# A change to a kernel

A Trainium2 kernel in Tile. Each change is traced through the code before it is run; then its result is given, and at the end why.

## The inputs

From the reference program:

~~~python
kernel_name = 'mk_gnn_resnorm_d1_gnn_r8_82d4e1'
~~~

The reference program's inputs, by name, type and shape:

~~~text
x: float32 [12500, 128]
src: int32 [200000]
dst: int32 [200000]
edge_attr_42: float32 [200000, 42]
edge_weight: float32 [200000]
node_vec: float32 [12500]
L0_gnn_w_rel1: float32 [10, 128, 128]
L0_gnn_root1: float32 [128, 128]
L0_gnn_b1: float32 [128]
L0_gnn_w_rel2: float32 [10, 128, 128]
L0_gnn_root2: float32 [128, 128]
L0_gnn_b2: float32 [128]
~~~

## The kernel

This version passes the check below. Parts that the changes do not touch are left out, as marked.

~~~python
from contextlib import ExitStack
import concourse.bass as bass
import concourse.tile as tile
from concourse import bass_isa, mybir
from concourse.bass import ds
from concourse.masks import make_identity
from concourse._compat import with_exitstack
F32 = mybir.dt.float32
BF16 = mybir.dt.bfloat16
I32 = mybir.dt.int32
AF = mybir.ActivationFunctionType
ALU = mybir.AluOpType
AX = mybir.AxisListType
PSUM = bass.MemoryType.PSUM
# ... lines 15 to 17 left out
P = 128
NREL = 10
EMB = 16
RS = 32
WN = 12
KW = NREL * WN
WZ = 48
WMAX = 120
SPREAD = 128
G = 16
QB = 4
# ... lines 29 to 39 left out
YB = 512
RN = 2 * YB
RW = RN + WMAX
RT = 11
# ... lines 44 to 58 left out
def rgcn_resnorm_kernel(ctx: ExitStack, tc: tile.TileContext, x, src, dst, attr, w_rel1, root1, b1,
# ... lines 60 to 74 left out
    assert lap in starts
# ... lines 76 to 87 left out
    assert STEP * E == P * N and C == P and E % GT == 0 and 0 < HALF < P and NT % CT and parts[-1][1] > 1
    assert all(s % P == 0 for s in starts)
    assert all(done_after(k) * STEP + OFF < starts[k] + RN for k in range(NBLK) if done_after(k) < NT)
    assert all(N <= starts[k] + RN for k in range(NBLK) if done_after(k) == NT)
# ... lines 92 to 96 left out
    ER = RT * P
    assert NR <= P and T0 <= 2 * CT and ER < 2048 and 2048 * LOW <= 1 << 24
    epochs = []
    for k in range(K0, K1 + 1):
        r = max(0, -(-(QB * (finished_in(k) + READY) - T0) // RT))
        assert r < NR and (not epochs or epochs[-1][1] < r)
# ... lines 103 to 109 left out
    for k, a, b in rows_of:
        f = starts[k + 1] / N
        groups.append((a, b, min(ER, int(ER * (1 - f) + 4.25 * (ER * f * (1 - f)) ** 0.5) + 1), ER * (1 - f),
                       SIGMAS ** 2 * ER * f * (1 - f)))
        mean += [ER * (1 - f)] * (b - a)
        var += [ER * f * (1 - f)] * (b - a)
    cap_of = [cap for a, b, cap, *_ in groups for _ in range(a, b)]
    def extents(a, b, base):
        to, at = [], base
        for r in range(a, b):
            m, d = sum(mean[a:r]), (SIGMAS ** 2 * sum(var[a:r])) ** 0.5
            e, g = sum(mean[a:r + 1]), (SIGMAS ** 2 * sum(var[a:r + 1])) ** 0.5
            to.append((max(base, int(base + m - d) - 1), int(base + e + g) + 3))
        return to
# ... lines 124 to 129 left out
    def nodes_at(u, at):
        a, b = rows_at(u, at)
        return STEP * (T0 + RT * a) - OFF, min(N - 1, STEP * (T0 + RT * (b + 1)) + OFF + WN)
    sections, slots, extent = [], 0, [{}, {}]
# ... lines 134 to 146 left out
        slots = -(-slots // P) * P
# ... lines 148 to 150 left out
    def floor_of(t):
        return starts[sum(done_after(k) <= t for k in range(NBLK - 1))]
# ... lines 153 to 156 left out
    def width2(u):
        w = row_width(rows_at(u, extent[u >= UX])[1])
        assert w <= WMAX
# ... lines 160 to 175 left out
    gpool = fast.enter_context(tc.tile_pool(name="gpool", bufs=GB))
    dpool = fast.enter_context(tc.tile_pool(name="dpool", bufs=OB))
    first_layer = ExitStack()
    ps_z = first_layer.enter_context(tc.tile_pool(name="ps_z", bufs=5, space=PSUM))
# ... lines 180 to 190 left out
    def rows_from(to, a, c, left, n):
# ... lines 192 to 194 left out
        nc.sync.dma_start(to[:full, :n], bass.AP(a.tensor, a.offset + c * CE - left, [[P, full], [1, n]]))
        if last:
            m = n
            nc.sync.dma_start(to[full:p, :m], bass.AP(a.tensor, a.offset + E - P - left, [[P, 1], [1, m]]))
# ... lines 199 to 210 left out
        t0 = max(0, c * CT - shift)
# ... lines 212 to 216 left out
    def to_edges(to, at, c):
        pt, t0, p = at
        return early(c, nc.vector.tensor_copy(to[:, t0:t0 + p], pt[:, :p]))
# ... lines 220 to 251 left out
    nc.vector.tensor_scalar(riota, iota[:, :NREL], -1.0, float(NREL), op0=ALU.mult, op1=ALU.add)
    bank = ps_c.tile([P, YB], F32, name="bank")
    at = [0]
    def in_bank(n):
        at[0] += n
        assert at[0] <= YB
# ... lines 258 to 266 left out
    first = float(chunk_rows(NCH - 1) * P) - 0.5
# ... lines 268 to 283 left out
    def places():
# ... lines 285 to 289 left out
        for size in (YB, P):
# ... lines 291 to 294 left out
            if size == YB:
                early(0, nc.vector.tensor_scalar(lows, lows, float(YB // P), None, op0=ALU.mult))
        early(0, nc.vector.tensor_scalar(lows, lows, float(P), None, op0=ALU.mult))
        early(0, nc.vector.tensor_scalar(b_f, off, float(OFF), -float(OFF), op0=ALU.min, op1=ALU.max))
# ... lines 299 to 301 left out
        early(0, nc.vector.tensor_scalar(b_i, b_f, 0.0, float(N - 1), op0=ALU.max, op1=ALU.min))
        early(0, nc.vector.tensor_scalar(b_i, b_i, RN - 1, None, op0=ALU.bitwise_and))
        nc.vector.tensor_tensor(off, off, off, op=ALU.mult)
        nc.vector.tensor_scalar(off, off, float(OFF) ** 2 + 0.5, None, op0=ALU.is_gt)
# ... lines 306 to 311 left out
    some = keep.tile([P, 1], F32, name="some")
    def more(to, r, by):
        nc.vector.tensor_scalar(some, place, r - 0.5, float(by), op0=ALU.is_gt, op1=ALU.mult)
        nc.vector.tensor_tensor(to, to, some, op=ALU.add)
    def row_limits():
        nc.vector.memset(seen_below, float(starts[K0 + 1]))
        for i in range(3):
            nc.vector.memset(rooms[:, i:i + 1], float(groups[0][2 + i]))
# ... lines 320 to 329 left out
    def tile_limits():
        u = keep.tile([P, NC2], F32, name="u")
        for c in range(NC2):
            nc.vector.tensor_scalar(u[:, c:c + 1], place, float(c * P), None, op0=ALU.add)
# ... lines 334 to 336 left out
        for to, first in zip(reach_of, (low_of, high_of)):
            nc.vector.memset(to, 0.0)
            for i, t in enumerate(first):
                nc.vector.scalar_tensor_tensor(to, u, t - 0.5, to, op0=ALU.is_gt, op1=ALU.add)
# ... lines 341 to 344 left out
        for r, to in sections[1:]:
            more(first_of, r, to - was)
            was = to
        nc.vector.tensor_scalar(high, low, -1.0, float(16 * TOPN + 15), op0=ALU.mult, op1=ALU.add)
        a, b = reach_of
        nc.vector.tensor_scalar(a, a, -float(STEP * RT), float(TOPN - (STEP * T0 - OFF)), op0=ALU.mult, op1=ALU.add)
        nc.vector.tensor_scalar(b, b, float(STEP * RT), float(STEP * (T0 + RT) + OFF + WN), op0=ALU.mult, op1=ALU.add)
        nc.vector.tensor_scalar(b, b, float(N - 1), -1.0, op0=ALU.min, op1=ALU.mult)
        nc.vector.tensor_scalar(b, b, float(TOPN), None, op0=ALU.add)
# ... lines 354 to 366 left out
    def argmax(c, ty, v, p, n, pool, ri, top):
        early(c, nc.vector.tensor_reduce(top[:p], v, axis=AX.X, op=ALU.max))
        eq = pool.tile([P, n, NREL], F32, name="eq")
        nc.vector.tensor_tensor(eq[:p], v, top[:p, :, None].to_broadcast([p, n, NREL]), op=ALU.is_equal)
        nc.vector.tensor_tensor(eq[:p], eq[:p], ri[:p, None, :].to_broadcast([p, n, NREL]), op=ALU.mult)
        nc.vector.tensor_reduce(top[:p], eq[:p], axis=AX.X, op=ALU.max)
        nc.vector.tensor_scalar(ty, top[:p], -1.0, float(NREL), op0=ALU.mult, op1=ALU.add)
# ... lines 374 to 415 left out
    def keys_turned(c, got, d_f):
# ... lines 417 to 419 left out
        nc.vector.scalar_tensor_tensor(key[:p], got[1][:p], float(WN), key[:p], op0=ALU.mult, op1=ALU.add)
        return turned(key, c)
    def checked(c, d_f):
# ... lines 423 to 426 left out
        nc.vector.tensor_tensor(far[:p], d_f[:p, L + 1:], d_f[:p, :P], op=ALU.is_equal)
# ... lines 428 to 431 left out
        nc.vector.tensor_scalar(f[:p, 1:2], f[:p, 1:2], float(WN) - 0.5, None, op0=ALU.is_gt)
# ... lines 433 to 435 left out
        t0 = max(0, c * CT - 1)
# ... lines 437 to 439 left out
        t0, p, n = window_of(c)
# ... lines 441 to 447 left out
    def same(c, kh, d):
# ... lines 449 to 454 left out
        nc.vector.tensor_tensor(eq[:p], kpP[:p, None, :R].to_broadcast([p, DB, R]), fore, op=ALU.is_equal)
# ... lines 456 to 467 left out
        t0, p, n = window_of(c)
# ... lines 469 to 501 left out
        at = keys_turned(c, got, d_f)
# ... lines 503 to 515 left out
        held = [pc]
        del pc
        at = weights_turned(c, held)
# ... lines 519 to 548 left out
            nc.tensor.transpose(pt[:, t * P:t * P + h], xb[:h, t, :], ident[:h, :h])
        nc.scalar.activation(fT[:, :n], pt[:, :n], AF.Copy)
        return fT
    def summed(fT, k, l):
        n0, n, subs = block(k)
        po = ps_f.tile([P, YB], F32, name="pf")
        nc.tensor.matmul(po[:, :n], rsb[l], fT[:, :n], start=True, stop=False)
        nc.tensor.matmul(po[:, :n], ident, acc[:, n0:n0 + n], start=False, stop=True)
        return shifted(po, k, l)
    def shifted(po, k, l):
        n = block(k)[1]
        tail = {NBLK - 1: "e", NBLK - 2: "d"}.get(k, "")
        a = fin.tile([P, P if tail else YB], F32, name="a" + tail)
        nc.scalar.activation(a[:, :n], po[:, :n], AF.Identity if l else AF.Relu, bias=bsb[l])
        return a
    def block_rows(a, k, l):
        n0, n, subs = block(k)
        pr = ps_f.tile([P, 4, C], F32, name="pf")
        for t, h in subs:
            nc.tensor.transpose(pr[:h, t, :], a[:, t * P:t * P + h], ident)
        if not l:
            nc.sync.dma_start(hT[:, n0:n0 + n], a[:, :n])
            hb = fin.tile([P, 4, C], F32, name="hb")
            for p, s in spans(k):
                nc.scalar.activation(hb[:p, s], pr[:p, s], AF.Copy)
            rows_dma(hb, hD, k, True)
        return pr
    def spans(k):
        n = block(k)[1]
        return [(p, slice(a, b)) for p, a, b in ((P, 0, n // P), (n % P, n // P, -(-n // P))) if p and b > a]
    def normed(k, xb, pr):
        v = fin.tile([P, 4, C], F32, name="v")
        mv = small.tile([P, 4, 2], F32, name="mv")
        rstd = small.tile([P, 4], F32, name="rstd")
        _, n, subs = block(k)
        for p, s in spans(k):
            nc.vector.tensor_tensor(v[:p, s], pr[:p, s], xb[:p, s], op=ALU.add)
        for t, h in subs:
            st = small.tile([P, nc.vector.BN_STATS_DIM], F32, name="st")
            nc.vector.bn_stats(st[:h], v[:h, t, :])
            nc.vector.bn_aggr(mv[:h, t, :], st[:h])
        for p, s in spans(k):
            nc.scalar.activation(rstd[:p, s], mv[:p, s, 1], AF.Sqrt, bias=eps[:p])
            nc.vector.reciprocal(rstd[:p, s], rstd[:p, s])
        o = fin.tile([P, 4, C], F32, name="o")
        for t, h in subs:
            nc.vector.tensor_scalar(o[:h, t, :], v[:h, t, :], mv[:h, t, 0:1], rstd[:h, t:t + 1],
                                    op0=ALU.subtract, op1=ALU.mult)
        rows_dma(o, out, k, True)
    HELD = "clamped to a node on the chip"
    def cleared(l, k, h):
        n0, n, _ = block(k)
        o = n0 % RN
        H = NREL // 2
        nc.scalar.activation(cc[:, l, h * H:(h + 1) * H, o:o + n], zero[:, None, :n].to_broadcast([P, H, n]), AF.Copy)
    def folded(ls, k, w):
        if block(k)[0] % RN or not k:
            return
        s, e = cc[:, ls, :, :w], cc[:, ls, :, RN:RN + w]
        nc.vector.tensor_tensor(s, s, e, op=ALU.add)
        nc.vector.memset(e, 0.0)
    def projected(k, l, last, po=None, more=True, ring=None):
        n0, n, _ = block(k)
        o = n0 % RN
        if po is None:
            po = ps_f.tile([P, YB], F32, name="pf")
        for r in range(NREL if more else 0):
            nc.tensor.matmul(po[:, :n], wsb[l][:, r, :], cc[:, l if ring is None else ring, r, o:o + n],
                             start=(r == 0), stop=False)
        w, f = last
        nc.tensor.matmul(po[:, :n], w, f[:, :n], start=not more, stop=True)
        return po
    def stored(hb, b, k):
        rows_dma(hb, XH[b][:, C:], k, True)
    def gathered(g, j, table, idx, n):
        nc.gpsimd.indirect_dma_start(out=g[:, j * C:(j + n) * C], out_offset=None, in_=table,
                                     in_offset=bass.IndirectOffsetOnAxis(ap=idx, axis=0))
# ... lines 626 to 632 stand in the diff
        if w == WN:
# ... lines 634 to 642 stand in the diff
        lims = [(lo % RN, hi % RN) if lo // RN == hi // RN else (0, RN - 1) for lo, hi in lims]
        vals = nc.values_load_multi_w_load_instructions(
            row, engines=[DVE], min_val=min(a for a, _ in lims), max_val=max(b for _, b in lims),
            skip_runtime_bounds_check_because="clamped to these nodes on the chip")[1]
        return [nc.s_assert_within(v, a, b, skip_runtime_bounds_check_because="clamped to these nodes on the chip")
                for v, (a, b) in zip(vals, lims)]
    def sum_into(ls, zp, at, off, w, shift=0):
        m = NREL * w
        if ls.stop - ls.start == 2:
            s = cc[:, :, :, ds(off, w)]
            z = zp[:, at:at + 2 * m].rearrange("c (l r n) -> c l r n", r=NREL, n=w)
        else:
            s = cc[:, ls.start, :, shift:][:, :, ds(off, w)]
            z = zp[:, at:at + m].rearrange("c (r n) -> c r n", n=w)
        nc.vector.tensor_tensor(s, s, z, op=ALU.add)
    class Later:
        def __init__(self):
            self.due = []
        def at(self, t, f):
            self.due.append((t, f))
        def run(self, t):
            while True:
                now = [d for d in self.due if d[0] <= t]
                if not now:
                    return
                for d in now:
                    self.due.remove(d)
                    d[1](t)
        def job(self, t, g, unit):
            def step(t):
                wait = next(g, None)
                if wait is not None:
                    self.at(t + wait * unit, step)
            self.at(t, step)
    ALL, ONE, TWO = slice(0, 2), slice(0, 1), slice(1, 2)
    END = 1 << 30
    def table_rows(b, a):
        n = min(2 * YB, N - a)
        h = n // P * P
        nc.scalar.dma_start(XH[b][a:a + n, :C], x[a:a + n, :])
        if h:
            nc.scalar.dma_start(XH[b][a:a + h, C:].rearrange("(t p) c -> p t c", p=P),
                                zero[:, None, :C].to_broadcast([P, h // P, C]))
        if n - h:
            nc.scalar.dma_start(XH[b][a + h:a + n, C:], zero[:n - h, :C])
    def layer_1():
        todo = Later()
        done = 0
        zps, ohs, xbs, fTs = {}, {}, {}, {}
        offs, row = None, None
        big = [k for k in range(NBLK) if block(k)[1] == YB]
        def finish(k, t):
            if k < NBLK - 2:
                todo.run(END)
            if k not in fTs:
                xbs[k] = rows_in(k)
                fTs[k] = features_in(k, 0, xbs[k])
            u = QB if t < NT else 0
            folded(ALL, k, WN)
            po = [projected(k, 0, (rsb[0], fTs[k]))]
            both = starts[k + 1] > bounds(T0)[0] if k + 1 < NBLK else True
            reused = starts[k] + RN < N
            assert not reused or t + 7 * u <= (starts[k] + RN - OFF - WN) // STEP
            def rows_out(_):
                a = po.pop()
                a = fin_a.setdefault(k, shifted(a, k, 0))
                pr = ps_f.tile([P, 4, C], F32, name="pf")
                n0, n, subs = block(k)
                for i, h in subs:
                    nc.tensor.transpose(pr[:h, i, :], a[:, i * P:i * P + h], ident)
                po.append(pr)
            def rows_kept(_):
                pr = po.pop()
                hb = fin.tile([P, 4, C], F32, name="hb")
                for p, s in spans(k):
                    nc.scalar.activation(hb[:p, s], pr[:p, s], AF.Copy)
                rows_dma(hb, hD, k, True)
                if k <= K1:
                    first = 0 if k <= K0 else (k - K0) % 2
                    stored(hb, first, k)
                    if k < K1:
                        assert k <= K0 or t >= first_seen[k - 1]
                        when = t + 8 * QB if k < K0 else first_seen[k] + 2 * QB
                        todo_late.append((when, lambda t: stored(hb, 1 - first, k)))
            def second(_):
# ... lines 728 to 739 left out
            if k < NBLK - 1:
                todo.at(t + (9 if k >= NBLK - 3 else 3) * u, second)
                todo.at(t + (9 if k >= NBLK - 3 else 5) * u, second_kept)
            else:
                todo.run(t)
                todo.run(END)
                todo.at(t, second)
# ... lines 747 to 786 left out
        for p in range(-AHEAD, NPT + BEHIND):
            if p + AHEAD < NPT:
                t0, n = parts[p + AHEAD]
                ohs[p + AHEAD] = ones(keyE[:, t0:t0 + n], iotaP, n, WN)
            if 0 <= p + AHEAD - 1 < NPT:
                t0, n = parts[p + AHEAD - 1]
                for j in reversed(range(n)):
                    weighted(ohs[p + AHEAD - 1], j, KW, wE[:, t0 + j:t0 + j + 1])
# ... lines 795 to 797 left out
            if p < NPT:
                t0, n = parts[p]
                plain = t0 + n <= T0
                if not plain or p % 2 == 0:
                    g = gpool.tile([P, GQ * C], F32, name="g")
                slot = [p % 2 * QB + j if plain else 2 * j for j in range(n)]
# ... lines 804 to 810 left out
                made = (g, ohs.pop(p), slot)
# ... lines 812 to 814 left out
            def products(g, oh, slot):
                t0, n = parts[p]
                zps[p] = [ps_z.tile([P, YB], F32, name="zp") for _ in range(0, n, 2)]
                for j in range(n):
                    i = t0 + j
                    zp, a = zps[p][j // 2], j % 2 * 2 * KW
                    for l in (0, 1) if i >= T0 else (0,):
                        nc.tensor.matmul(zp[:, a + l * KW:a + (l + 1) * KW], g[:, (slot[j] + l) * C:(slot[j] + l + 1) * C],
                                         oh[:, j * KW:(j + 1) * KW], start=True, stop=True)
            def sums():
# ... lines 825 to 835 left out
                for j in range(n):
                    i = t0 + j
                    sum_into(ALL if i >= T0 else ONE, zps[q][j // 2], j % 2 * 2 * KW, offs[i % G], WN)
                del zps[q]
# ... lines 840 to 854 left out
        assert not todo_late and not jobs.due
# ... lines 856 to 882 left out
    ps_m = fast.enter_context(tc.tile_pool(name="ps_m", bufs=1, space=PSUM))
    ps_y = fast.enter_context(tc.tile_pool(name="ps_y", bufs=3, space=PSUM))
# ... lines 885 to 889 left out
    nc.vector.tensor_scalar(spread, columns[:, :NREL], float(SPREAD), None, op0=ALU.mult)
    mask = ps_m.tile([P, 3 * YB], I32, name="go")
    iotaM = mask[:, P + ER - KW:P + ER].bitcast(F32)
    nc.vector.tensor_copy(iotaM, columns[:, :KW])
    tables = {WN: iotaM}
    packed = comp.tile([P, -(-NT2 // P), 2 * P], F32, name="packed")
    def brought_together(ready, first):
        EW = P + ER
        spans_ = {}
        at = 0
        for name, m in (("A", EW), ("X", EW), ("Y", EW), ("K", ER), ("S", ER), ("V", ER), ("Z", P)):
# ... lines 901 to 904 left out
        skip = flat[:NR, at:at + ER // 2].bitcast(BF16)
        turn = flat[:, at + ER // 2:at + ER].bitcast(BF16)
        below = flat[:, EW + P:EW + P + ER // 2].bitcast(BF16)
        at += ER
        real = E - (NT - RT) * P
        nc.vector.memset(Si[:, real:], -1)
        for to, a, o in ((Si, src, 0), (A[:, P:], CN, 0), (K, KD, L)):
            whole = NR - 1 if to is Si else NR
            for r, n in ((0, NR // 16 * 16), (NR // 16 * 16, whole - NR // 16 * 16)):
                nc.sync.dma_start(to[r:r + n], bass.AP(a.tensor, a.offset + o + (T0 + r * RT) * P, [[ER, n], [1, ER]]))
            if whole < NR:
                nc.sync.dma_start(to[whole:NR, :real], bass.AP(a.tensor, a.offset + o + (NT - RT) * P, [[ER, 1], [1, real]]))
        tri, wide = flat[:, at:at + P], flat[:, at + P:at + P + NREL * WZ].rearrange("p (r n) -> p r n", n=WZ)
        assert at + P + NREL * WZ <= NREL * RW
        yield 1
        nc.vector.tensor_tensor(wide, spread[:, :, None].to_broadcast([P, NREL, WZ]),
                                columns[:, None, :WZ].to_broadcast([P, NREL, WZ]), op=ALU.add)
# ... lines 922 to 926 left out
        yield 1
        nc.scalar.activation(A[:, :P], zero[:NR, :P], AF.Copy)
        nc.scalar.activation(X[:, :P], zero[:NR, :P], AF.Copy)
        nc.scalar.activation(Y[:, :P], zero[:NR, :P], AF.Copy)
        none = iotaM[:NR, 0:1].to_broadcast([NR, ER])
        nc.vector.scalar_tensor_tensor(skip, Si, seen_below[:NR], none, op0=ALU.is_lt, op1=ALU.add)
        for a in range(0, RT, 4):
            pt = ps_f.tile([P, YB], F32, name="pf")
            n = min(RT - a, 4)
            for j in range(n):
                nc.tensor.matmul(pt[:, j * P:j * P + NR], skip[:, (a + j) * P:(a + j + 1) * P], identb[:NR, :NR],
                                 start=True, stop=True)
            for j in range(n):
                nc.scalar.activation(turn[:, (a + j) * P:(a + j) * P + NR], pt[:, j * P:j * P + NR], AF.Copy)
        nc.vector.scalar_tensor_tensor(V, Si, seen_below[:NR], none, op0=ALU.is_ge, op1=ALU.add)
        yield 1
        before = mask[:NR, :ER].bitcast(F32)
        for j in range(RT):
            for a in range(0, ER, YB):
                lo, hi = max(a, j * P), min(a + YB, ER)
                if lo < hi:
                    nc.tensor.matmul(before[:, lo:hi], turn[:, j * P:j * P + NR], below[:, lo - j * P:hi - j * P],
                                     start=(j == 0), stop=((j + 1) * P >= hi))
            if j in (1, 4):
                yield 1
        nc.vector.scalar_tensor_tensor(A[:, P:], Si, 128.0, A[:, P:], op0=ALU.mult, op1=ALU.add)
        nc.vector.scalar_tensor_tensor(K, K, low[:NR], none, op0=ALU.subtract, op1=ALU.max)
        f = comp.tile([P, 4], F32, name="fB")
        nc.vector.tensor_scalar(f[:NR, 0:1], before[:, ER - 1:], -1.0, float(ER), op0=ALU.mult, op1=ALU.add)
        nc.vector.tensor_tensor(f[:NR, 1:2], f[:NR, 0:1], rooms[:NR, 1:2], op=ALU.subtract)
        nc.vector.tensor_copy(f[:NR, 2:3], rooms[:NR, 2:3])
        po = ps_f.tile([P, YB], F32, name="pf")
        nc.tensor.matmul(po[:NR, :3], tri[:NR, :NR], f[:NR, :3], start=True, stop=True)
        nc.vector.scalar_tensor_tensor(before, before, float(LOW), K, op0=ALU.mult, op1=ALU.add)
        yield 1
        nc.vector.tensor_tensor(f[:NR, 1:3], f[:NR, 1:3], po[:NR, 1:3], op=ALU.add)
        nc.vector.tensor_tensor(f[:NR, 1:2], f[:NR, 1:2], f[:NR, 1:2], op=ALU.mult)
        nc.vector.tensor_tensor(f[:NR, 1:2], f[:NR, 1:2], f[:NR, 2:3], op=ALU.is_gt)
        nc.vector.tensor_tensor(fl[:NR], fl[:NR], f[:NR, 1:2], op=ALU.max)
        nc.vector.tensor_tensor(f[:NR, 2:3], f[:NR, 0:1], rooms[:NR, 0:1], op=ALU.is_gt)
        nc.vector.tensor_tensor(fl[:NR], fl[:NR], f[:NR, 2:3], op=ALU.max)
        start = comp.tile([P, 4], I32, name="start")
        nc.vector.tensor_tensor(start[:NR, 0:1], po[:NR, 0:1], first_of[:NR], op=ALU.add)
        nc.vector.tensor_scalar(start[:NR, 1:2], start[:NR, 0:1], P - 1, None, op0=ALU.bitwise_and)
        nc.vector.tensor_scalar(start[:NR, 2:3], start[:NR, 0:1], 7, None, op0=ALU.arith_shift_right)
        nc.vector.tensor_scalar(f[:NR, 2:3], start[:NR, 1:2], -float(LOW), float(P * LOW), op0=ALU.mult, op1=ALU.add)
        nc.vector.tensor_copy(f[:NR, 3:4], start[:NR, 2:3])
        d0, d1 = X.bitcast(I32), Y.bitcast(I32)
        nc.vector.scalar_tensor_tensor(d0[:, P:], before, f[:NR, 2:3], V, op0=ALU.add, op1=ALU.mult)
        yield 1
        go, gl = mask[:NR, :EW - KW], Z.bitcast(I32)
        assert 64 < KW < P
        for s in range(11):
            m = 1 << s
            l = P - m
            near = s < 7 and l < KW
            nc.vector.tensor_scalar(go, d0[:, KW:], LOW << s, None, op0=ALU.bitwise_and)
            if near:
                nc.vector.tensor_scalar(gl[:, l:KW], d0[:, l:KW], LOW << s, None, op0=ALU.bitwise_and)
                nc.vector.scalar_tensor_tensor(d1[:, l:KW], gl[:, l:KW], 0.5, d0[:, l:KW], op0=ALU.is_lt, op1=ALU.mult)
            elif s >= 7:
                nc.vector.tensor_copy(d1[:, :KW], d0[:, :KW])
            nc.vector.scalar_tensor_tensor(d1[:, KW:], go, 0.5, d0[:, KW:], op0=ALU.is_lt, op1=ALU.mult)
            yield 1
            c = max(m, KW)
            for to, a in ((d1, d0), (A, A)):
                if near:
                    nc.vector.copy_predicated(to[:, l - m:KW - m], gl[:, l:KW], a[:, l:KW])
                nc.vector.copy_predicated(to[:, c - m:EW - m], go[:, c - KW:], a[:, c:])
            d0, d1 = d1, d0
            yield 1
        far = 3 * EW
        v = flat[:NR, far:far + EW]
        for a, b, t in ((0, KW, gl[:, :KW]), (KW, EW, go)):
            q = t.bitcast(F32)
            nc.vector.tensor_scalar(t, d0[:, a:b], LOW - 1, None, op0=ALU.bitwise_and)
            nc.vector.tensor_scalar(q, t, -1.0, high[:NR], op0=ALU.mult, op1=ALU.add)
# ... lines 1004 to 1015 stand in the diff
        both = bass.AP(A.tensor, A.offset, [A.ap[0], [far, 2], [1, EW]])
        def put(i, c):
            u0, u1 = c * P, min(NT2, c * P + P) - 1
# ... lines 1019 to 1025 stand in the diff
            hot = hots[i % 2]
            nc.vector.tensor_tensor(hot[:, :m], columns[:NR, None, :].to_broadcast([NR, m, P]),
                                    qc[:NR, :m, None].to_broadcast([NR, m, P]), op=ALU.is_equal)
            pp = ps_f.tile([P, YB], F32, name="pf")
            for j in range(m):
                nc.tensor.matmul(pp[:p, :2 * P], hot[:, j, :p], both[:, :, j * P:(j + 1) * P], start=(j == 0), stop=(j == m - 1))
            nc.scalar.activation(packed[:p, c], pp[:p, :2 * P], AF.Copy)
        put(0, first[0])
        yield 1
        head = listed(first[0])
        for i, c in enumerate(first[1:]):
            put(i + 1, c)
            next(head, None)
            yield 1
        for _ in head:
            yield 1
        ready.add(first[0])
        for a in range(0, NREL * RW, YB):
            m = min(NREL * RW - a, YB)
            nc.scalar.activation(flat[:, a:a + m], zero[:, :m], AF.Copy)
            if a // YB % 8 == 7:
                yield 1
        ready.add("ring")
        for c in first[1:]:
            yield from listed(c)
            ready.add(c)
    def listed(c):
        u0 = c * P
        p = min(P, NT2 - u0)
        la, lk = packed[:, c, :P], packed[:, c, P:]
        li = comp.tile([P, P], I32, name="li")
        s_f = comp.tile([P, P], F32, name="bs_f")
        nc.vector.tensor_copy(li[:p], la[:p])
        si = comp.tile([P, P], I32, name="si")
        nc.vector.tensor_scalar(si[:p], li[:p], 7, None, op0=ALU.arith_shift_right)
        nc.vector.tensor_scalar(s_f[:p], si[:p], float(N - 1), None, op0=ALU.min)
        ps = ps_f.tile([P, YB], F32, name="pf")
        nc.tensor.transpose(ps[:, :p], s_f[:p], ident[:p, :p])
        ki = comp.tile([P, P], I32, name="ki")
        dn = comp.tile([P, P], F32, name="dn")
        nc.vector.tensor_copy(ki[:p], lk[:p])
        nc.vector.tensor_scalar(si[:p], ki[:p], 4, None, op0=ALU.arith_shift_right)
        b = comp.tile([P, 4], F32, name="bB")
        bi = comp.tile([P, 1], I32, name="biB")
        def by_tile(to, vals):
            nc.vector.memset(to, float(vals[0]))
            for i in range(1, p):
                if vals[i] != vals[i - 1]:
                    nc.vector.tensor_scalar(b[:, 3:4], place, i - 0.5, float(vals[i] - vals[i - 1]), op0=ALU.is_gt, op1=ALU.mult)
                    nc.vector.tensor_tensor(to, to, b[:, 3:4], op=ALU.add)
        nc.vector.tensor_reduce(b[:p, 0:1], si[:p], axis=AX.X, op=ALU.max)
        nc.vector.tensor_scalar(b[:p, 0:1], b[:p, 0:1], reach_of[1][:p, c:c + 1], reach_of[0][:p, c:c + 1],
                                op0=ALU.max, op1=ALU.min)
        nc.vector.tensor_scalar(bi[:p], b[:p, 0:1], -1.0, float(TOPN), op0=ALU.mult, op1=ALU.add)
        nc.vector.tensor_scalar(bi[:p], bi[:p], RN - 1, None, op0=ALU.bitwise_and)
        nc.scalar.dma_start(rowB[:, u0:u0 + p], bi[:p])
        nc.vector.tensor_scalar(ki[:p], ki[:p], 15, None, op0=ALU.bitwise_and)
        nc.vector.tensor_scalar(b[:p, 1:2], b[:p, 0:1], float(15 * SPREAD), None, op0=ALU.add)
        nc.vector.tensor_scalar(dn[:p], si[:p], -1.0, b[:p, 1:2], op0=ALU.mult, op1=ALU.add)
        key = comp.tile([P, P], F32, name="keyb")
        nc.vector.scalar_tensor_tensor(key[:p], ki[:p], -float(SPREAD), dn[:p], op0=ALU.mult, op1=ALU.add)
        yield 1
        nc.vector.tensor_copy(idxB[:, u0:u0 + p], ps[:, :p])
        pk = ps_f.tile([P, YB], F32, name="pf")
        nc.tensor.transpose(pk[:, :p], key[:p], ident[:p, :p])
        v = comp.tile([P, P], F32, name="vB")
        nc.vector.tensor_scalar(v[:p], la[:p], 0.5, None, op0=ALU.is_gt)
        nc.vector.tensor_tensor(dn[:p], dn[:p], v[:p], op=ALU.mult)
        nc.vector.tensor_reduce(b[:p, 1:2], dn[:p], axis=AX.X, op=ALU.max)
        by_tile(b[:, 2:3], [15 * SPREAD + width2(u) - 0.5 for u in range(u0, u0 + p)])
        nc.vector.tensor_tensor(b[:p, 1:2], b[:p, 1:2], b[:p, 2:3], op=ALU.is_gt)
        nc.vector.tensor_tensor(fl[:p], fl[:p], b[:p, 1:2], op=ALU.max)
        nc.vector.tensor_scalar(li[:p], li[:p], P - 1, None, op0=ALU.bitwise_and)
        w = comp.tile([P, P], F32, name="wb")
        nc.vector.tensor_scalar(w[:p], li[:p], 1.0, None, op0=ALU.max)
        nc.vector.reciprocal(w[:p], w[:p])
        nc.vector.tensor_tensor(w[:p], w[:p], v[:p], op=ALU.mult)
# ... lines 1103 to 1115 left out
    def layer_2():
        def units(a, b):
            u, r = a, []
            while u < b:
# ... lines 1120 to 1123 left out
                r.append([(True, u, n, min(WZ, w - c), c, w) for c in range(0, w, WZ)])
# ... lines 1125 to 1127 left out
        bunches = [(0, False, t, min(QB, T0 - t), WN, 0, WN) for t in range(0, T0, QB)]
        def work(us):
            return sum(n * (w * (NREL + 7) + 100) for _, _, n, w, _, _ in us)
        def taken_in_turns(mean):
            rest = [list(walk) for walk in walks]
            order = []
            while sum(us[0][2] for us in order) < LEAD:
                order.append(rest[0].pop(0))
            end = []
            while sum(us[0][2] for us in end) < LAST:
# ... lines 1138 to 1151 left out
        bunches += [(l,) + b for l, us in order for b in us]
        NB = len(bunches)
        issued = [0]
        for l, second, t0, n, w, c, _ in bunches:
            issued.append(issued[-1] + (0 if c else n))
        NG = issued[-1]
        def reach(b):
            _, second, t0, n, _, _, w = b
            r = [(bounds2 if second else bounds)(t) for t in range(t0, t0 + n)]
            return min(lo for lo, _ in r), max(hi for _, hi in r) + w
        reaches = [reach(b) for b in bunches]
        edge = STEP * (T0 + RT * SPLIT)
        shared = edge - OFF, edge + OFF + WN
# ... lines 1165 to 1169 left out
        walk_of, clear = [], []
        for l in range(2):
            for a, b in zip(ends[l], ends[l][1:]):
                assert 0 < b - a <= YB and a // RN == (b - 1) // RN
                ranges[-1].append((a, b - a))
                walk_of.append(l)
                clear.append(a + RN < (shared[1], N)[l] + WMAX)
        NB2 = len(ranges[-1])
        partial = walk_of.index(1)
        final = partial - 1
        assert ranges[-1][final][0] + ranges[-1][final][1] == shared[1]
        def done_at(k):
            n0, n = ranges[-1][k]
            return 1 + max(p for p, b in enumerate(bunches) if b[0] == walk_of[k] and (reaches[p][0] < n0 + n))
        def free_until(k):
            n0 = ranges[-1][k][0]
            p = next((p for p, b in enumerate(bunches) if b[0] == walk_of[k] and reaches[p][1] > n0 + RN), NB)
            return issued[p]
        todo, jobs = Later(), Later()
        xbs, fTs = {}, {}
        turn_of = [[k for k in range(NB2) if walk_of[k] == l] for l in range(2)]
        def fetched(k):
            if k in fTs:
                return
            n0, n, subs = block(k)
            tail = "e" if walk_of[k] or k == final else ""
            if k != partial:
                assert k != final or partial in ended
                xbs[k] = (comp if tail else fin).tile([P, 4, C], F32, name="xb" + tail)
                rows_dma(xbs[k], x, k, False)
            fTs[k] = (comp if tail else fin).tile([P, 4 * P], F32, name="fT" + tail)
            nc.sync.dma_start(fTs[k][:, :n], T2[:, n0:n0 + n])
        def finish(k, i):
            todo.run(END)
            fetched(k)
            ring = 1 - walk_of[k]
            n0, n, subs = block(k)
            u = (1 if n > YB * 5 // 8 else 0.7) if i < NG else 0
            folded(slice(ring, ring + 1), k, max([b[6] for b, (lo, hi) in zip(bunches, reaches)
                                                  if b[0] == walk_of[k] and lo < n0 < hi] + [WN]))
            po = [projected(k, 1, (ident, fTs[k]), ring=ring)]
            following = turn_of[walk_of[k]]
            if k == partial:
                following = turn_of[1][1:2]
            else:
                following = following[following.index(k) + 1:][:1]
            if k == NB2 - 1:
                following = [final]
            elif following == [final]:
                following = []
            def turn(_):
                a = fin.tile([P, YB], F32, name="a")
                nc.scalar.activation(a[:, :n], po.pop()[:, :n], AF.Copy)
                if k == partial:
                    nc.sync.dma_start(T2[:, n0:n0 + n], a[:, :n])
                    fetched(following[0])
                    return
                pr = ps_f.tile([P, 4, C], F32, name="pf")
                for b, h in subs:
                    nc.tensor.transpose(pr[:h, b, :], a[:, b * P:b * P + h], ident)
                po.append(pr)
            def norm(_):
                normed(k, xbs[k], po.pop())
                if following:
                    fetched(following[0])
            by = free_until(k) if clear[k] else END
            assert i < by, (k, i, by)
            todo.at(min(i + 6 * u, by), turn)
            if clear[k]:
                todo.at(min(i + 8 * u, by), lambda i: cleared(ring, k, 0))
                todo.at(min(i + 12 * u, by), lambda i: cleared(ring, k, 1))
            if k != partial:
                todo.at(i + 10 * u, norm)
        fetched(0)
        fetched(partial)
        due = sorted((done_at(k), k) for k in range(NB2))
        ended = set()
# ... lines 1247 to 1253 stand in the diff
        jobs.job(0, brought_together(ready, wanted), QB)
        made = 0
        for p in range(-AH, NB + BE):
            if p + AH < NB:
# ... lines 1258 to 1264 stand in the diff
                    weighted(ohs[p + AH - 1], j, NREL * w, (wB if second else wE)[:, t0 + j:t0 + j + 1])
            if p == -AH:
                jobs.run(0)
            if p < 0:
                continue
# ... lines 1270 to 1276 stand in the diff
                            g = gpool.tile([P, GQ * C], F32, name="g")
                        gs[second, t0 + j] = g, made % GQ
                        made += 1
                        idx = (idxB if second else idxE)[:, t0 + j:t0 + j + 1]
                        gathered(g, gs[second, t0 + j][1], hD, idx, 1)
                m = NREL * w
                for j in range(n):
                    gt, b = gs[second, t0 + j]
                    nc.tensor.matmul(zp[:, j * m:(j + 1) * m], gt[:, b * C:(b + 1) * C], oh[:, j * m:(j + 1) * m],
                                     start=True, stop=True)
                    if c + w == whole:
                        del gs[second, t0 + j], gt
                i = issued[p + 1]
            if flag is None and i >= NG - 8 * QB:
                flagged()
                flag = 0
            jobs.run(i)
            q = p - BE
            if q >= 0:
                l, second, t0, n, w, c, whole = bunches[q]
                assert not l or "ring" in ready
                for j in range(n):
                    t = t0 + j
                    if (second, t) not in offs:
                        if second:
                            m = min(GB2, (UX, NT2)[l] - t)
                            assert {t // P, (t + m - 1) // P} <= ready
                            vals = offsets(rowB[:, t:t + m], t, m, bounds2)
                        else:
                            m = min(GB2, T0 - t)
                            if t % CT == 0:
                                row = rows_.tile([1, CT], I32, name="row")
                                nc.scalar.dma_start(row, b_i[t // CT:t // CT + 1, :])
                            vals = offsets(row[:, t % CT:t % CT + m], t, m, bounds)
                        offs = {k: v for k, v in offs.items() if k[0] and (k[1] >= UX) != l}
                        offs.update({(second, t + d): v for d, v in enumerate(vals)})
                    ring = 1 - l
                    sum_into(slice(ring, ring + 1), zps[q], j * NREL * w, offs[second, t], w, c)
                del zps[q]
            while due and due[0][0] <= q + 1 and (i >= busy or i >= NG or clear[due[0][1]] and i + 2 >= free_until(due[0][1])):
                k = due.pop(0)[1]
                finish(k, i)
                ended.add(k)
                busy = i + (13 if block(k)[1] > YB * 5 // 8 else 9)
            todo.run(i)
        done = len(ended)
        todo.run(END)
        assert not jobs.due and done == NB2
        return nc.values_load_multi_w_load_instructions(
            flag_i[0:1, 0:1], min_val=0, max_val=1, skip_runtime_bounds_check_because=HELD)[1][0]
    flag = layer_2()
    in_order.close()
    fast.close()
    gp = ctx.enter_context(tc.tile_pool(name="gp", bufs=2))
    ga = ctx.enter_context(tc.tile_pool(name="ga", bufs=1))
    gps = ctx.enter_context(tc.tile_pool(name="gps", bufs=1, space=PSUM))
    acc = ga.tile([P, NPAD], F32, name="acc")
    def window(b0, k):
        return nc.s_assert_within(b0 + k * W, 0, N - 1, skip_runtime_bounds_check_because=(
            "a tile's last window starts at or before its greatest node"))
    def relations(ty, dt):
        o = gp.tile([P, RS], dt, name="rel" + ("b" if dt == BF16 else "f"))
        nc.vector.tensor_scalar(o, iota[:, :RS], ty, None, op0=ALU.is_equal)
        return o
    def each_tile(before, stages):
        with tc.For_i(0, E, GT) as e:
            d_i = gp.tile([P, 1], I32, name="gd_i")
            nc.sync.dma_start(d_i[:GT], dst[ds(e, GT)].rearrange("(e o) -> e o", o=1))
            a = gp.tile([P, 1, D], F32, name="ga")
            nc.sync.dma_start(a[:GT, 0], attr[ds(e, GT), :])
            ty = gp.tile([P, 1], F32, name="gty")
            nc.vector.memset(ty, 0.0)
            argmax(2, ty[:GT], a[:GT, :, EMB:EMB + NREL], GT, 1, gp, riota,
                   gp.tile([P, 1], F32, name="gtop"))
            d = gp.tile([P, 1], F32, name="gd")
            mx = gp.tile([P, 2], F32, name="gmx")
            nc.vector.memset(d, -1.0)
            nc.vector.memset(mx[:, 1:2], -float(FAR))
            nc.vector.tensor_copy(d[:GT], d_i[:GT])
            nc.vector.tensor_copy(mx[:, 0:1], d)
            nc.vector.tensor_scalar(mx[:GT, 1:2], d[:GT], -1.0, None, op0=ALU.mult)
            gm = gp.tile([P, 2], F32, name="gm")
            nc.gpsimd.partition_all_reduce(gm, mx, P, bass_isa.ReduceOp.max)
            base = gp.tile([P, 1], F32, name="gbase")
            nc.vector.tensor_scalar(base, gm[:, 1:2], -1.0, 0.0, op0=ALU.mult, op1=ALU.max)
            nc.vector.tensor_scalar(base, base, float(N - 1), None, op0=ALU.min)
            bw = gp.tile([P, 2], I32, name="gbw")
            nc.vector.tensor_copy(bw[:, 0:1], base)
            nc.vector.tensor_tensor(d, d, base, op=ALU.subtract)
            span = gp.tile([P, 1], F32, name="gspan")
            nc.vector.tensor_tensor(span, gm[:, 0:1], base, op=ALU.subtract)
            nc.vector.tensor_scalar(span, span, 0.0, float(N - 1), op0=ALU.max, op1=ALU.min)
            nc.vector.tensor_copy(bw[:, 1:2], span)
            nc.vector.tensor_scalar(bw[:, 1:2], bw[:, 1:2], 7, None, op0=ALU.arith_shift_right)
            nc.vector.tensor_scalar(bw[:, 1:2], bw[:, 1:2], 1.0, None, op0=ALU.add)
            state = before(e, ty)
            nw = nc.values_load(bw[0:1, 1:2], min_val=1, max_val=-(-N // W), skip_runtime_bounds_check_because=HELD)
            b0 = nc.values_load(bw[0:1, 0:1], engines=[DVE, SP], min_val=0, max_val=N - 1,
                                skip_runtime_bounds_check_because=HELD)
            for body, after in stages:
                dw = gp.tile([P, 1], F32, name="gdw")
                nc.vector.tensor_copy(dw, d)
                with tc.For_i(0, nw, 1) as k:
                    body(dw, state, window(b0, k))
                    nc.vector.tensor_scalar(dw, dw, -float(W), None, op0=ALU.add)
                if after:
                    state = after(state)
    def g_count(d, rel, off):
        oh = gp.tile([P, W], BF16, name="gohb")
        nc.vector.tensor_scalar(oh, iota, d, None, op0=ALU.is_equal)
# ... lines 1387 to 1406 left out
    def g_look(d, st, off):
# ... lines 1408 to 1414 left out
        nc.vector.scalar_tensor_tensor(junk, iota, d, pl, op0=ALU.is_equal, op1=ALU.mult, accum_out=part)
        nc.vector.tensor_tensor(v, v, part, op=ALU.add)
    def g_messages(l):
        def messages(st):
# ... lines 1419 to 1422 left out
            for r in range(NREL):
                vr = gp.tile([P, 1], F32, name="gvr")
                nc.vector.tensor_scalar(vr, ty, float(r), v, op0=ALU.is_equal, op1=ALU.mult)
# ... lines 1426 to 1436 left out
    def g_add(d, ms, off):
        oh = gp.tile([P, W], F32, name="gohf")
        nc.vector.tensor_scalar(oh, iota, d, None, op0=ALU.is_equal)
# ... lines 1440 to 1475 left out
~~~

## The check

Each version is built for the chip and then run in the instruction-level simulator with its race detector on. The run must end, and the outputs must be finite and agree with the reference within bounds. A version can fail by a data race, a semaphore race, a deadlock, NaN or inf, wrong values, a read of memory that it has not written, or a refusal by the build. The simulator fills memory that was never written with NaN and refuses most reads of bytes that still belong to an earlier tile. Tile gives a tile its slot at its first write; tiles of one tag take their slots in the order in which the code first writes them, while other ready work may be reordered; a deadlock over slots is found when the kernel is built.

## Change 1, to the kernel above

~~~diff
--- before.py
+++ after.py
@@ -626,7 +626,7 @@
     def weighted(oh, j, m, w):
         s = oh[:, j * m:(j + 1) * m]
         nc.scalar.activation(s, s, AF.Copy, scale=w)
-    def ones(keys, cols, n, w):
+    def ones(keys, cols, n, w, c=0):
         oh = dpool.tile([P, YB], F32, name="oh")
         m = NREL * w
         o = oh[:, :n * m]
@@ -634,9 +634,14 @@
             nc.vector.tensor_tensor(o.rearrange("p (t m) -> p t m", m=m), cols[:, None, :m].to_broadcast([P, n, m]),
                                     keys[:, :, None].to_broadcast([P, n, m]), op=ALU.is_equal)
         else:
-            nc.vector.tensor_tensor(o.rearrange("p (t r n) -> p t r n", r=NREL, n=w),
-                                    cols[:, None, :, :w].to_broadcast([P, n, NREL, w]),
-                                    keys[:, :, None, None].to_broadcast([P, n, NREL, w]), op=ALU.is_equal)
+            to = o.rearrange("p (t r n) -> p t r n", r=NREL, n=w)
+            a = cols[:, None, :, :w].to_broadcast([P, n, NREL, w])
+            b = keys[:, :, None, None].to_broadcast([P, n, NREL, w])
+            if c:
+                assert n == 1
+                nc.vector.scalar_tensor_tensor(to[:, 0], a[:, 0], float(c), b[:, 0], op0=ALU.add, op1=ALU.is_equal)
+            else:
+                nc.vector.tensor_tensor(to, a, b, op=ALU.is_equal)
         return oh
     def offsets(row, t0, n, limits):
         lims = [limits(t0 + j) for j in range(n)]
@@ -1004,12 +1009,9 @@
             nc.vector.scalar_tensor_tensor(v[:, a:b], d0[:, a:b], 0.5, q, op0=ALU.is_gt, op1=ALU.mult)
         nc.vector.scalar_tensor_tensor(A, d0, 0.5, A, op0=ALU.is_gt, op1=ALU.mult)
         yield 1
-        for c in range(0, WMAX, WZ):
-            w = min(WZ, WMAX - c)
-            t = mask[:, c * NREL:(c + w) * NREL].bitcast(F32).rearrange("p (r n) -> p r n", n=w)
-            nc.vector.tensor_scalar(t, wide[:, :, :w], float(c), None, op0=ALU.add)
-            tables[c, WZ] = t
-        assert WMAX * NREL <= ER
+        assert WZ * NREL <= YB
+        tables[WZ] = mask[:, :WZ * NREL].bitcast(F32).rearrange("p (r n) -> p r n", n=WZ)
+        nc.vector.tensor_copy(tables[WZ], wide)
         n = -(-NT2 // P)
         assert sorted(first) == list(range(n))
         hots = [t[:, :EW].rearrange("r (c t) -> r c t", t=P) for t in (X, Y)]
@@ -1019,7 +1021,7 @@
             p = u1 + 1 - u0
             m = max(-(-(P - 1 + cap_of[r]) // P) for r in range(rows_at(u0, extent[u0 >= UX])[0], rows_at(u1, extent[u1 >= UX])[1] + 1))
             assert m * P <= EW
-            o = WMAX * NREL + i * (EW // P)
+            o = WZ * NREL + i * (EW // P)
             assert o + EW // P <= EW - KW
             qc = mask[:, o:o + EW // P].bitcast(F32)
             nc.vector.tensor_scalar(qc[:NR, :m], columns[:NR, :m], f[:NR, 3:4], -float(u0), op0=ALU.add, op1=ALU.add)
@@ -1247,7 +1249,8 @@
         busy = 0
         flag = None
         gs, ohs, zps, offs = {}, {}, {}, {}
-        AH, BE = 4, 2
+        AH, BE = 4, 3
+        plain = sum(not b[1] for b in bunches)
         i = 0
         ready = set()
         wanted = list(dict.fromkeys(c for _, second, t0, n, *_ in bunches if second for c in (t0 // P, (t0 + n - 1) // P)))
@@ -1258,7 +1261,7 @@
                 l, second, t0, n, w, c, _ = bunches[p + AH]
                 keys = keyB if second else keyE
                 assert not second or {t0 // P, (t0 + n - 1) // P} <= ready
-                ohs[p + AH] = ones(keys[:, t0:t0 + n], tables[(c, WZ) if second else WN], n, w)
+                ohs[p + AH] = ones(keys[:, t0:t0 + n], tables[WZ if second else WN], n, w, c)
             if 0 <= p + AH - 1 < NB:
                 l, second, t0, n, w, c, _ = bunches[p + AH - 1]
                 for j in reversed(range(n)):
@@ -1270,7 +1273,12 @@
             if p < NB:
                 l, second, t0, n, w, c, whole = bunches[p]
                 oh = ohs.pop(p)
-                zp = zps[p] = ps_y.tile([P, YB], F32, name="zp")
+                if p % 5 > 2 and p >= plain and "ring" in ready:
+                    b = p % 5 - 2
+                    zp = mask[:, b * YB:(b + 1) * YB].bitcast(F32)
+                else:
+                    zp = ps_y.tile([P, YB], F32, name="zp")
+                zps[p] = zp
                 if not c:
                     for j in range(n):
                         if made % GQ == 0:
~~~

### Trace

1. The diff in order.
 - `ones` gains `c=0`. For `c` nonzero it issues one `scalar_tensor_tensor` (`a + c == b`) into the `oh` tile (dpool).
 - `brought_together` keeps one table, `tables[WZ]`, in `mask[:, :480]`, copied from `wide`. It replaces the tables stored per `c` up to column 1200.
 - `qc` moves from `mask` column 1200 + 12i to 480 + 12i.
 - `BE` goes from 2 to 3, and `plain` counts the first-section bunches.
 - The `ones` call takes `tables[WZ]` and `c`.
 - `zp` becomes bank 1 or 2 of `mask` for `p % 5` in {3, 4}, once `p >= plain` and `"ring"` is ready. Otherwise it is a `ps_y` tile (3 slots).

2. Sizes. RT = 11, so ER = 1408 and EW = 1536. `mask` is 1536 columns of 4 bytes, three banks: 0..511, 512..1023, 1024..1535. `iotaM` is columns 1416..1535, in bank 2. KW = 120 and WZ·NREL = 480, so `assert WZ * NREL <= YB` holds and the table stays in bank 0.

3. Is the new instruction legal and equal in value? For `c = 48`, `a[:, 0]` is [P, 10, w] from PSUM, `b[:, 0]` is a broadcast key in SBUF, and the output `to[:, 0]` has the same shape in SBUF. The Trainium skill allows a VectorE instruction one tensor input from PSUM, and there is one here. The old table held `wide + c`; the new instruction adds `c` before the comparison. Values are small integers, exact in fp32.

4. Does `assert n == 1` hold for `c > 0`? `r.append([(True, u, n, min(WZ, w - c), c, w) ...])` gives each part the same `n`. A part with c = 48 implies a first part 48 wide, and `oh[:, :n * m]` with m = 480 fits in 512 columns only for n = 1. The assertion follows from the shape that already had to fit.

5. Who writes `tables[WZ]`, and over what? `nc.vector.tensor_copy(tables[WZ], wide)` comes after the loop reading `go` (columns 0..1415) through `q`, all on VectorE in the same tile. `wide` lies in `flat`, written at an early step and zeroed only in the later `for a in range(0, NREL * RW, YB)` loop. The copy precedes `ready.add(first[0])`, and `ones` for a second bunch asserts its chunk is in `ready`.

6. `qc`: i = 0 is 480..491, i = 1 is 492..503, i = 2 is 504..515, crossing into bank 1. It is written and read by VectorE only. The puts all come before `ready.add("ring")`, so no `zp` sits in bank 1 when they are issued, and later reuse is a tracked dependency inside one tile. `both` and `hots` are SBUF. `o + EW // P <= EW - KW` has more room than before.

7. `zp` in bank 2 against `iotaM`. A bunch of n·m = 480 covers columns 1024..1503 and overwrites `iotaM`. Who reads `iotaM` after that? `tables[WN]` serves non-second bunches only; they head the list, since `bunches` starts with them and `bunches += ...` appends the second ones. At p = plain, `ones` has already been issued for every plain bunch (it runs AH = 4 ahead). `none` is last used before `"ring"`. Printed `listed` uses no `mask` column; lines 1103 to 1115 are left out. The overwrite meets no printed later reader.

8. Same-bank accesses. PE writes banks 1 or 2, VectorE reads the bank 0 table. Reading `zps[q]` in bank 1 while PE writes bank 2 is different banks. The same bank is reused 5 bunches later, after its sum, and Tile orders a write against an earlier read of one tile. Each matmul has `start=True, stop=True`, so leftover data from `before` is overwritten, not added to. `before` was already a bitcast view of `mask` used as a matmul output, so that form is legal.

9. Slots with five buffers. For second bunches, p = 5k + 0, 1, 2 take the three `ps_y` slots and 3, 4 take `mask`. Live at iteration p are p, p−1, p−2, p−3: four of five. Tile p's slot comes from p − 5, summed at iteration p − 2. That part is clean.

10. Slots in the plain part, and in second bunches before `"ring"`. All are `ps_y` tiles, three slots. At p = 3 the matmuls write tile 3 while 0, 1, 2 hold slots, and the sum of q = 0 stands later in the same iteration. With BE = 2 the sum of p − 3 stood in iteration p − 1, so this is new: tile 3's first write waits on code after it.

11. Is that wait a cycle? The sum of q = 0 needs `zps[0]` (written at p = 0), `offs` (a row DMA and VectorE loads) and `cc`. None needs tile 3. The write of tile 3 needs only the release of tile 0. In data dependencies there is no loop.

12. What lies between? `jobs.run(i)` emits a step of `brought_together`, for instance matmuls into `before` followed by VectorE reading `before[:, ER - 1:]`. If both engines kept strict code order, PE would hold those matmuls behind tile 3's, and VectorE would hold sum 0 behind the read of `before`: a cycle. The stated rule is that first writes within a tag keep code order, while other ready work may be reordered. The `before` matmuls belong to another tag and can pass the blocked ones; sum 0 can also pass the read. `in_order` is closed after `layer_2`, but its opening is in lines left out; whether it forbids such passing is not shown. On the printed rule the wait resolves, at a cost in overlap.

13. Build-time assertions with BE = 3. `finish(k, i)` runs with `i = issued[p + 1]`, p = q + 3, one bunch later than before, and `assert i < by` compares it to `free_until(k)`. Blocks are at most 512 nodes and the ring is 1024, so the end of a block and `n0 + RN` are at least 512 nodes apart. The loop also forces a finish at `i + 2 >= free_until(...)`. The exact margin depends on left-out lines; nothing printed shows it consumed.

14. `offs`: entries are fetched at the first q that needs one of them and used from that q on, so a larger `BE` moves both together. The tail `range(-AH, NB + BE)` grows by one and drains q = NB − 1. `flagged()` depends on `i` only. The local `b` is rebound in `gt, b = gs[...]` only after `zp` is formed. `plain` collides with no printed name in `layer_2`.

15. Weighing. Values, legality, banks and the `mask` overwrite close. The riskiest new access is the `ps_y` first write at p = 3 with BE = 3. It closes by the independence of `sum_into(slice(ring, ring + 1), zps[q], ...)` from the blocked write, with ready work free to pass. The main residual is a slot deadlock if the left-out `in_order` setup pins engine order; next comes the `assert i < by` margin. The forecast is that the version should pass, with deadlock as the alternative.

Verdict before the run: it passes the check (chance of passing: 57 in 100).

### Result

The version deadlocked.

~~~text
DeadlockException: Deadlock detected!
Tile zp_19801 (needed by I-19815, InstMatmult from kernel.py::1293) is waiting for a slot of tag 'zp' (without tag= or offset=, a tile's tag is its name) of pool 'ps_y' (bufs=3); all of that tag's slots are held by zp_19664, zp_19717, zp_19747.
Tile g_20408 (needed by I-20411, InstDMACopy from kernel.py::624) is waiting for a slot of tag 'g' (without tag= or offset=, a tile's tag is its name) of pool 'gpool' (bufs=7); all of that tag's slots are held by g_19802, g_19905, g_19981, g_20057, g_20133, g_20221, g_20327.
If the tiles on a line above must be live at the same time, raise bufs= for their tag or give some of them another tag.
  line 1480, in kernel: with _tile.TileContext(nc) as tc:
~~~

## Trying a fix

Step 10 found it and step 12 the cycle. `zp_19801` needs a fourth `ps_y` slot while `zp_19664`, `zp_19717` and `zp_19747` hold all three; the `BE = 3` sum stands later. The `g_20408` line likely follows from the blocked matmuls. Use lag 2 until `mask` supplies two buffers.

~~~diff
--- before.py
+++ after.py
@@ -1250,5 +1250,5 @@
         flag = None
         gs, ohs, zps, offs = {}, {}, {}, {}
-        AH, BE = 4, 3
+        AH, BE, lag = 4, 3, 2
         plain = sum(not b[1] for b in bunches)
         i = 0
@@ -1274,5 +1274,7 @@
                 l, second, t0, n, w, c, whole = bunches[p]
                 oh = ohs.pop(p)
-                if p % 5 > 2 and p >= plain and "ring" in ready:
+                if p % 5 == 3 and p >= plain and "ring" in ready:
+                    lag = BE
+                if p % 5 > 2 and lag == BE:
                     b = p % 5 - 2
                     zp = mask[:, b * YB:(b + 1) * YB].bitcast(F32)
@@ -1300,6 +1302,6 @@
                 flag = 0
             jobs.run(i)
-            q = p - BE
-            if q >= 0:
+            q = p - lag
+            if q in zps:
                 l, second, t0, n, w, c, whole = bunches[q]
                 assert not l or "ring" in ready
~~~

With lag 2, tile p - 3 is summed before tile p is written, so three slots suffice. The switch falls on `p % 5 == 3`: the next two tiles use `mask`, one iteration sums nothing, and afterwards the three `ps_y` tiles return after their sums. `q in zps` skips the repeated index and the negative ones at the start. The remaining risks are a left-out reader of `iotaM` or a hidden ordering fault in `mask`; both look smaller than the fault cured. Chance of passing: 80 in 100.

The patched version passed the check.

The run confirms that summing with lag 2 until residue 3 clears the deadlock; the patched version was not run on a chip. The patch cures the fault for the check. It gives up the third bunch of lag in the plain bunches and until the switch, which can come up to four bunches after the first one that finds both `p >= plain` and `"ring" in ready`. The run tests the three hunks together, and does not show whether a step of `brought_together` lay in the cycle, or which.

## Why change 1 failed

The rule is that a tag has only `bufs` slots, and a first write that needs another must wait for the release of a tile whose last use the code may place later. The message gives the slots and the code gives the lag. Before the change, `BE = 2` protected these lines: tile p - 3 was summed in iteration p - 1, before tile p was written, so p, p - 1 and p - 2 filled the three slots.

The trip is likely at p = 4, not at the p = 3 of step 10. The blocked `zp` is numbered just before a new `g` tile, so `made % GQ == 0` held at that bunch's first gather. The slots in `layer_1` reach 7, so `GQ` is at least 8, while `made` is 12 at p = 3 and 16 at p = 4. What kept the sum from issuing is not printed; likely it is work between the blocked write and the sum, ordered behind the blocked matmuls.

On a chip. The build stops while the instructions are being ordered, so no program exists and nothing reaches a chip.

The trace in hindsight. Step 10 found the wait, and step 11 holds for data dependencies. Step 12 sketched a cycle, then let the sum pass because "other ready work may be reordered". That the scheduler would use this freedom was assumed, and step 15 rested its forecast on it.

Step 12's example fits the likely trip. By the printed yields, the step that reads `before[:, ER - 1:]` runs at p = 4, between tile 4's matmuls and the sum of q = 1. At p = 3 the step issues only matmuls into `before`, so the sum of q = 0 could still pass.

Step 9 called the five-buffer part clean from its steady state alone. In change 1 the first bunch that finds `"ring"` ready, if its residue modulo 5 is 0, 1 or 2, asks for a fourth slot as well, because tiles p - 1, p - 2 and p - 3 are all in `ps_y`. The fix has its own such point. At a switch from lag 2 to lag 3, two earlier `ps_y` tiles are still live and one iteration sums nothing. If the switch falls on residue 0 or 1 modulo 5, the next bunch asks for a fourth slot. The patched version waits for residue 3, where that bunch and the next one use `mask`.

To carry over. When a change lengthens the lag between filling a tile and its last read, count live tiles against `bufs` in every phase of the loop, including the one before extra buffers exist and the switch between phases. If a tile's first write needs a slot freed only by later code, do not count on reordering to free it.
